# A change to a kernel

A Trainium2 kernel in raw Bass. Each change is traced through the code before it is run; then its result is given, and at the end why.

## The inputs

From the reference program:

~~~python
kernel_name = 'mk_vit_tower_postln_d2_tok_img1024_r4_f84a5c'
~~~

The reference program's inputs, by name, type and shape:

~~~text
x: float32 [16, 256, 256, 1]
L0_tok_Wa: float32 [1024, 1]
L0_tok_ba: float32 [1]
L0_tok_Wd1: float32 [3072, 3]
L0_tok_bd1: float32 [3]
L0_tok_Wd2: float32 [12288, 3]
L0_tok_bd2: float32 [3]
L0_tok_Wd3: float32 [49152, 3]
L0_tok_bd3: float32 [3]
L0_attn_Wq: float32 [256, 256]
L0_attn_bq: float32 [256]
L0_attn_Wk: float32 [256, 256]
L0_attn_bk: float32 [256]
L0_attn_Wv: float32 [256, 256]
L0_attn_bv: float32 [256]
L0_attn_Wo: float32 [256, 256]
L0_attn_bo: float32 [256]
L0_ffn_gate_w: float32 [256, 8]
L0_ffn_gate_b: float32 [8]
L0_ffn_w1: float32 [8, 256, 512]
L0_ffn_b1: float32 [8, 512]
L0_ffn_w2: float32 [8, 512, 256]
L0_ffn_b2: float32 [8, 256]
L1_attn_attn_circuit_params: float32 [16, 16]
L1_attn_ffn_circuit_params: float32 [16]
L1_attn_w1: float32 [1024, 16]
L1_attn_b1: float32 [1024]
L1_attn_w2: float32 [256, 1024]
L1_attn_b2: float32 [256]
L1_attn_gamma1: float32 [256]
L1_attn_beta1: float32 [256]
L1_attn_gamma2: float32 [256]
L1_attn_beta2: float32 [256]
L1_ffn_wg: float32 [256, 8]
L1_ffn_W1: float32 [8, 256, 1024]
L1_ffn_b1: float32 [8, 1024]
L1_ffn_W2: float32 [8, 1024, 256]
L1_ffn_b2: float32 [8, 256]
~~~

## The kernel

This version passes the check below. Parts that the changes do not touch are left out, as marked.

~~~python
import numpy as np
from contextlib import ExitStack
import concourse.bass as bass
from concourse import mybir
F32 = mybir.dt.float32
F32R = mybir.dt.float32r
BF16 = mybir.dt.bfloat16
I32 = mybir.dt.int32
U32 = mybir.dt.uint32
ALU = mybir.AluOpType
ACT = mybir.ActivationFunctionType
AX = mybir.AxisListType.X
P = 128
IMAGES, SEQ, D = 16, 256, 256
TOKENS = IMAGES * SEQ
TILES = TOKENS // P
TPI = SEQ // P
HEADS, HD = 16, 16
GROUPS, IPG, ROWS = 4, 4, 8
E = 8
# ... lines 21 to 25 left out
CAP = int(TOKENS / E * 1.25) + 1
# ... lines 27 to 36 left out
class Chain:
    def __init__(self, eng, sem):
        self.eng, self.sem, self.n = eng, sem, 0
    def link(self, ins):
        self.n += 1
        ins.then_inc(self.sem, 1)
        self.eng.wait_ge(self.sem, self.n)
    def run(self, ins):
        self.n += 1
        ins.then_inc(self.sem, 1)
    def reset(self):
        if self.n:
            self.eng.sem_inc(self.sem, -self.n)
        self.n = 0
class Semaphores:
# ... lines 52 to 56 left out
    def pair(self, name):
        return [self(f"{name}{u}") for u in range(2)]
# ... lines 59 to 64 left out
def tower(nc, a, out):
    ctx = ExitStack()
    def sb(name, shape, dt=F32):
        return ctx.enter_context(nc.sbuf_tensor(name, shape, dt))
    def sem(name):
        return ctx.enter_context(nc.semaphore(name))
    def dram(name, shape, dt=F32):
        return nc.dram_tensor(name, shape, dt, kind="Internal").ap()
    with ctx:
# ... lines 74 to 77 left out
        y1_d = dram("y1_d", (MOE1_TILES * P, D))
        ident = sb("ident", [P, P])
        before = sb("before", [P, P], BF16)
# ... lines 81 to 84 left out
        minus_half = sb("minus_half", [P, TPI])
# ... lines 86 to 89 left out
        gates1 = sb("gates1", [P, TILES, 1])
# ... lines 91 to 93 left out
        slot1 = sb("slot1", [P, TILES, 1], I32)
        s = {n: sem(n) for n in ("made", "dve_c", "act_c", "pool_c", "rows_out0", "rows_out1", "stored0", "stored1", "padded0", "padded1", "gathered0", "gathered1")}
        def constants():
            with nc.Block() as block:
                @block.gpsimd
                def _(pool):
# ... lines 100 to 111 left out
                    c.link(nc.gpsimd.memset(minus_half[:], -0.5))
                    c.reset()
        constants()
        tokenise(nc, a, h0_d, s)
        attention(nc, a, s, h0_d, h1_d, rows0_d, ident, before, ones, iota8, cnt, gates0, expert0, rank0, minus_half)
        experts(nc, a, s, 0, F0, MOE0_TILES, ACT.Relu, [f"L0_ffn_{n}" for n in ("w1", "b1", "w2", "b2")], rows0_d, y0_d, cnt,
                expert0, rank0, slot0, gates0, None, zeros, ident, iota8)
        middle(nc, a, s, h1_d, y0_d, h3_d, rows1_d, slot0, gates0, ident, before, ones, iota8, cnt, away1, expert1, rank1, minus_half)
        experts(nc, a, s, 1, F1, MOE1_TILES, ACT.Gelu, [f"L1_ffn_{n}" for n in ("W1", "b1", "W2", "b2")], rows1_d, y1_d, cnt,
                expert1, rank1, slot1, gates1, away1, zeros, ident, iota8, cap=CAP)
        finish(nc, a, s, h3_d, y1_d, out, slot1, gates1, minus_half)
def tokenise(nc, a, h0_d, s):
    ctx = ExitStack()
    x_v = a["x"].rearrange("(g b) (q r) w c -> g (b q) (r w c)", g=GROUPS, r=ROWS)
# ... lines 126 to 128 left out
    def sb(name, shape, dt=F32):
        return ctx.enter_context(nc.sbuf_tensor(name, shape, dt))
    sem = Semaphores(nc, ctx)
    with ctx:
        image = [sb(f"image{u}", [P, ROWS, D]) for u in range(2)]
# ... lines 134 to 151 left out
        back = [None, sb("back1", [P, HIGH[1], WIDE[1]]), sb("back2", [P, HIGH[2], WIDE[2]]), sb("back3", [P, HIGH[3], WIDE[3]])]
        rec = [sb(f"rec{u}", [P, ROWS, D]) for u in range(2)]
        sums = ctx.enter_context(nc.psum_tensor("sums", [P, 512], F32))
        loaded = [sem(f"image_loaded{u}") for u in range(2)]
        image_free = [sem(f"image_free{u}") for u in range(2)]
        params = sem("tok_params")
        made = sem("tok_made")
        analysed = [sem(f"analysed{u}") for u in range(2)]
        coefs_free = [sem(f"coefs_free{u}") for u in range(2)]
        parts = sem("parts")
        summed = sem("summed")
        shifted = sem("shifted")
        exped = sem("exped")
        rec_ready = [sem(f"rec_ready{u}") for u in range(2)]
        rec_stored = [sem(f"rec_stored{u}") for u in range(2)]
# ... lines 167 to 172 stand in the diff
                    for b in range(IPG):
# ... lines 174 to 181 stand in the diff
                        sp.sem_inc(rec_ready[u], -1)
                        sp.dma_start(h0_v[bass.ds(2 * g2 + u, 1)].rearrange("a p n -> p (a n)"),
                                     rec[u][:].rearrange("p r w -> p (r w)")).then_inc(rec_stored[u], 16)
                for u in range(2):
                    sp.wait_ge(rec_stored[u], 16)
                    sp.sem_inc(rec_stored[u], -16)
            @block.scalar
            def _(act):
                for b in range(IPG):
                    act.dma_start(weight[0][32 * b:32 * b + 32], a["L0_tok_Wa"].rearrange("(q n) k -> q (n k)", q=32)).then_inc(params, 16)
                for at, name in ((0, "L0_tok_ba"), (1, "L0_tok_bd1"), (4, "L0_tok_bd2"), (7, "L0_tok_bd3")):
                    k = a[name].shape[0]
                    act.dma_start(bias[:, at:at + k], a[name].rearrange("(o k) -> o k", o=1).broadcast_to([P, k])).then_inc(params, 16)
                for u in range(2):
                    act.wait_ge(image_free[u], 1)
                    act.sem_inc(image_free[u], -1)
                    act.dma_start(image[u][:].rearrange("p r w -> p (r w)"), x_v[2 + u]).then_inc(loaded[u], 16)
                with act.Fori(0, GROUPS):
# ... lines 200 to 203 left out
            def _(pool):
# ... lines 205 to 213 left out
                c.reset()
                for u in range(2):
                    pool.sem_inc(coefs_free[u], 1)
                with pool.Fori(0, GROUPS // 2):
                    for u in range(2):
                        pool.wait_ge(loaded[u], 16)
                        pool.sem_inc(loaded[u], -16)
                        pool.wait_ge(coefs_free[u], 1)
                        pool.sem_inc(coefs_free[u], -1)
                        src = image[u][:]
                        for l in (1, 2, 3):
                            r, w = HIGH[l - 1], WIDE[l]
                            pair = src.rearrange("p r (w two) -> p r w two", two=2)
                            lo, hi = split[:, 0, 0:r, 0:w], split[:, 1, 0:r, 0:w]
                            c.link(nc.gpsimd.tensor_tensor(lo, pair[:, :, :, 0], pair[:, :, :, 1], ALU.add))
                            c.link(nc.gpsimd.tensor_tensor(hi, pair[:, :, :, 0], pair[:, :, :, 1], ALU.subtract))
# ... lines 230 to 237 left out
                            src = low[u][l][:]
                        pool.sem_inc(analysed[u], 1)
                    c.reset()
            @block.tensor
            def _(pe):
                pe.wait_ge(made, 1)
                pe.sem_inc(made, -1)
                with pe.Fori(0, GROUPS):
# ... lines 246 to 249 left out
            def _(dve):
# ... lines 251 to 257 left out
                with dve.Fori(0, GROUPS // 2):
                    for u in range(2):
# ... lines 260 to 278 left out
                        c.link(nc.vector.tensor_reduce(top[:], three, axis=AX, op=ALU.max))
# ... lines 280 to 285 left out
                        c.link(nc.vector.tensor_reduce(total[:, 1:4], ethree, axis=AX, op=ALU.add))
# ... lines 287 to 317 left out
                    c.reset()
        sem.clear()
def variances(nc, dve, c, x, stats, moments, rstd, var_ok, rstd_ok):
    for t in range(TPI):
        (c.link if t == TPI - 1 else c.run)(nc.vector.bn_stats(stats[:, t, :], x[:, t, :]))
    for t in range(TPI):
        (c.link if t == TPI - 1 else c.run)(nc.vector.bn_aggr(moments[:, t, :], stats[:, t, :]))
    dve.sem_inc(var_ok, 1)
def inverse_root(nc, pool, c, minus_half, stats, moments, rstd, var_ok, rstd_ok):
    pool.wait_ge(var_ok, 1)
    pool.sem_inc(var_ok, -1)
    c.link(nc.gpsimd.tensor_scalar(rstd[:], moments[:, :, 1], EPS, None, ALU.add))
    c.link(nc.gpsimd.tensor_tensor(rstd[:], rstd[:], minus_half[:], ALU.pow))
    pool.sem_inc(rstd_ok, 1)
def normalise(nc, dve, c, x, to, stats, moments, rstd, var_ok, rstd_ok):
    dve.wait_ge(rstd_ok, 1)
    dve.sem_inc(rstd_ok, -1)
    for t in range(TPI):
        (c.link if t == TPI - 1 else c.run)(nc.vector.tensor_scalar(to[:, t, :], x[:, t, :], moments[:, t, 0:1], rstd[:, t:t + 1],
                                                                    ALU.subtract, ALU.mult))
def layer_norm(nc, dve, c, x, to, stats, moments, rstd, var_ok, rstd_ok):
    variances(nc, dve, c, x, stats, moments, rstd, var_ok, rstd_ok)
    normalise(nc, dve, c, x, to, stats, moments, rstd, var_ok, rstd_ok)
def attention(nc, a, s, h0_d, h1_d, rows0_d, ident, before, ones, iota8, cnt, gates0, expert0, rank0, minus_half):
    ctx = ExitStack()
    def sb(name, shape, dt=F32):
        return ctx.enter_context(nc.sbuf_tensor(name, shape, dt))
    sem = Semaphores(nc, ctx)
    pair = sem.pair
# ... lines 347 to 350 left out
    with ctx:
# ... lines 352 to 374 left out
        res = sb("res", [P, TPI, D])
        h1 = [sb(f"h1_{u}", [P, TPI, D]) for u in range(2)]
        h1T = sb("h1T", [P, 2, SEQ])
        stats, moments, rstd = sb("stats_a", [P, TPI, 6]), sb("moments_a", [P, TPI, 2]), sb("rstd_a", [P, TPI])
# ... lines 379 to 392 left out
        names = ("w_in b_in w_tr w_cp x_ok xt_ps xT_ok q_ps k_ps v_ps qh_ok kh_ok q_ok k_ok q_free k_free v_ok "
                 "q_out k_out s1_ok shift_ok sT_ps sT_ok sT_free sT_out s2_ok prob_ok quad_ok ot_ok on_ps att_ok "
                 "aT_ps aT_ok o_ps h1_pe h1_sp hT_ps hT_ok lg_ps away_ok ex_ok pick_ok rk_ps slot_ok s1_used xb_ok var_ok rstd_ok").split()
        q = {n: sem("a_" + n) for n in names}
        h1_out, x_in, x_free, xb_free = (pair("a_" + n) for n in ("h1_out", "x_in", "x_free", "xb_free"))
        stack_free, stack_in, shift_in = ([pair(f"a_{n}_{half}") for half in range(2)] for n in ("stack_free", "stack_in", "shift_in"))
        xr_in, xr_free, bank_free, av_free, ot_free, h1_free, vx_free = (pair("a_" + n) for n in
            ("xr_in", "xr_free", "bank_free", "av_free", "ot_free", "h1_free", "vx_free"))
        norm = (stats, moments, rstd, q["var_ok"], q["rstd_ok"])
        with nc.Block() as block:
            @block.sync
            def _(sp):
                for n in "qkvo":
                    sp.dma_start(raw[:], a[f"L0_attn_W{n}"].rearrange("(c p) d -> p c d", p=P)).then_inc(q["w_in"], 16)
# ... lines 407 to 417 left out
            def _(pe):
                for n in "qkvo":
                    pe.wait_ge(q["w_in"], 16)
                    pe.sem_inc(q["w_in"], -16)
# ... lines 422 to 478 left out
        with nc.Block() as block:
            @block.sync
            def _(sp):
# ... lines 482 to 510 left out
                def load(i, u):
                    sp.wait_ge(x_free[u], 1)
                    sp.sem_inc(x_free[u], -1)
                    sp.dma_start(x[u][:], h0_v[bass.ds(i, 1)].rearrange("a p t d -> (a p) t d")).then_inc(x_in[u], 16)
                def store(i, u):
                    sp.wait_ge(q["h1_sp"], 1)
                    sp.sem_inc(q["h1_sp"], -1)
                    sp.dma_start(h1_v[bass.ds(i, 1)].rearrange("a p t d -> (a p) t d"), h1[u][:]).then_inc(h1_out[u], 16)
                def residual(i, u):
                    sp.wait_ge(xr_free[u], 1)
                    sp.sem_inc(xr_free[u], -1)
                    sp.dma_start(xr[u][:], h0_v[bass.ds(i, 1)].rearrange("a p t d -> (a p) t d")).then_inc(xr_in[u], 16)
                turns(sp, idle | {"ld": load, "res": residual, "qk": qk, "st": stacks, "shift": shift_rows, "hT": store}, c)
            @block.gpsimd
            def _(pool):
# ... lines 526 to 534 left out
                def rk_(i, u):
                    pool.wait_ge(q["slot_ok"], 1)
                    pool.sem_inc(q["slot_ok"], -1)
                    for t in range(TPI):
                        for k in range(2):
                            pool.indirect_dma_start(
                                out=rows0_d, out_offset=bass.IndirectOffsetOnAxis(ap=row_i[u][:, t, k:k + 1], axis=0),
                                in_=h1[u][:, t, :], in_offset=None).then_inc(s["rows_out0"], 16)
# ... lines 543 to 551 left out
            def _(pe):
# ... lines 553 to 559 left out
                def xT_(i, u):
                    pe.wait_ge(x_in[u], 16)
                    pe.sem_inc(x_in[u], -16)
# ... lines 563 to 565 left out
                def qk(i, u):
                    pe.wait_ge(q["xT_ok"], 1)
                    pe.sem_inc(q["xT_ok"], -1)
# ... lines 569 to 657 left out
                def hT(i, u):
# ... lines 659 to 662 left out
                    turn(0, h1[u]).then_inc(q["hT_ps"], 1)
                def lg_(i, u):
                    pe.wait_ge(q["hT_ok"], 1)
                    pe.sem_inc(q["hT_ok"], -1)
# ... lines 667 to 686 left out
            def _(act):
# ... lines 688 to 694 left out
                def xT_(i, u):
# ... lines 696 to 700 left out
                    act.sem_inc(q["xT_ok"], 1)
                def qk(i, u):
                    for n, b, bias in (("q", 1, bq), ("k", 0, bk)):
# ... lines 704 to 707 left out
                        for o in range(2):
                            (c.link if o == 1 else c.run)(nc.scalar.activation(parts[n][:, 0, o, :], bank[b][:, o * SEQ:(o + 1) * SEQ], ACT.Identity,
                                                        bias=bias[:, o:o + 1]))
                        act.sem_inc(q[f"{n}h_ok"], 1)
# ... lines 712 to 742 left out
                def hT(i, u):
                    act.wait_ge(q["hT_ps"], 1)
                    act.sem_inc(q["hT_ps"], -1)
                    c.link(nc.scalar.activation(flat(h1T), bank[0][:], ACT.Copy))
                    act.sem_inc(bank_free[0], 1)
                    act.sem_inc(q["hT_ok"], 1)
                def lg_(i, u):
                    act.wait_ge(q["away_ok"], 1)
                    act.sem_inc(q["away_ok"], -1)
# ... lines 752 to 755 left out
            def _(dve):
# ... lines 757 to 762 left out
                def qk(i, u):
                    for n, b, bias in (("q", 1, bq), ("k", 0, bk)):
                        dve.wait_ge(q[f"{n}h_ok"], 1)
                        dve.sem_inc(q[f"{n}h_ok"], -1)
                        for o in range(2):
                            (c.link if o == 1 else c.run)(nc.vector.scalar_tensor_tensor(
# ... lines 769 to 772 left out
                def v_(i, u):
# ... lines 774 to 777 left out
                    for t in range(TPI):
                        (c.link if t == 1 else c.run)(nc.vector.tensor_tensor(
# ... lines 780 to 783 left out
                def p1(i, u, h):
                    dve.wait_ge(q["s1_ok"], 1)
                    dve.sem_inc(q["s1_ok"], -1)
                    ins = nc.vector.tensor_reduce(top[:, :, h], bank[2 + h % 2][:].rearrange("p (t s) -> p t s", t=TPI),
                                                  axis=AX, op=ALU.max)
# ... lines 789 to 799 left out
                def ot(i, u, k):
# ... lines 801 to 804 left out
                    for t in range(TPI):
                        (c.link if t == 1 else c.run)(nc.vector.tensor_tensor(
# ... lines 807 to 812 left out
                def out_(i, u):
# ... lines 814 to 817 left out
                    c.link(nc.vector.tensor_tensor(res[:].rearrange("p t d -> p (t d)"), bank[1][:],
# ... lines 819 to 821 left out
                    variances(nc, dve, c, res, *norm)
                def nrm(i, u):
                    dve.wait_ge(h1_free[u], 1)
                    dve.sem_inc(h1_free[u], -1)
                    normalise(nc, dve, c, res, h1[u], *norm)
                    dve.sem_inc(q["h1_pe"], 1)
                    dve.sem_inc(q["h1_sp"], 1)
                def lg_(i, u):
# ... lines 830 to 838 left out
                    dve.sem_inc(q["away_ok"], 1)
# ... lines 840 to 847 left out
                    c.link(nc.vector.tensor_reduce(den[:], ex[:], axis=AX, op=ALU.add))
                    c.link(nc.vector.reciprocal(den[:], den[:]))
                    c.link(nc.vector.tensor_tensor(gates0[:, bass.ds(TPI * i, TPI), :], ex[:, :, 0:2],
                                                   den[:].unsqueeze(2).to_broadcast([P, TPI, 2]), ALU.mult))
                def rk_(i, u):
# ... lines 853 to 860 left out
                    c.link(nc.vector.tensor_reduce(rank_f[:], prod[:], axis=AX, op=ALU.add))
# ... lines 862 to 864 left out
                    c.link(nc.vector.tensor_copy(rank0[:, bass.ds(TPI * i, TPI), :], rank_f[:]))
                    c.link(nc.vector.tensor_copy(expert0[:, bass.ds(TPI * i, TPI), :], idx_f[:]))
                turns(dve, idle | {"qk": qk, "v": v_, "p1": p1, "shift": shift_, "ot": ot, "out": out_, "nrm": nrm, "lg": lg_, "rk": rk_}, c)
        sem.clear()
def experts(nc, a, s, layer, width, count, act_fn, names, rows_d, y_d, cnt, expert, rank, slot, gates, away, zeros, ident, iota8,
# ... lines 870 to 873 left out
    def sb(name, shape, dt=F32):
        return ctx.enter_context(nc.sbuf_tensor(f"{name}_{layer}", shape, dt))
    sem = Semaphores(nc, ctx, f"_{layer}")
    pair = sem.pair
    K = slot.shape[2]
    with ctx:
        w1 = sb("w1", [P, E, 2, width])
        w2 = sb("w2", [P, E, width // P, D])
        b1, b2 = sb("b1", [P, E, width]), sb("b2", [P, E, D])
        x = [sb(f"ex{u}", [P, D]) for u in range(2)]
        xT = [sb(f"exT{u}", [P, 2, P]) for u in range(2)]
        h = sb("eh", [P, width])
        hT = sb("ehT", [P, width // P, P])
        y = [sb(f"ey{u}", [P, D]) for u in range(2)]
        kept, tiles, upto, last1, coef, base = (sb(n, [P, E]) for n in ("kept", "tiles", "upto", "last1", "coef", "base"))
        tiles_i = sb("tiles_i", [P, E], I32)
        tile_no = sb("tile_no", [P, maps])
        past = sb("past", [P, max(maps, TILES * K), E])
        tile_f = sb("tile_f", [P, maps])
        tile_expert, tile_row = sb("tile_expert", [P, maps], I32), sb("tile_row", [P, maps], I32)
        slot_f = sb("slot_f", [P, TILES, K])
        pad_f, pad_i = sb("pad_f", [P, E]), sb("pad_i", [P, E], I32)
        lane = sb("lane", [P, 1])
# ... lines 897 to 907 stand in the diff
            for step in STEPS:
                i = {"x2": n2, "g1": n1, "th": n1, "g2": n0}[step]
                if i is not None:
                    run[step](*i)
            c.reset()
        def turns(eng, run, c):
            steps(run, c, n2=(0, 0))
            steps(run, c, n2=(1, 1), n1=(0, 0))
            with eng.Fori(0, count // 2 - 1) as j:
                steps(run, c, n2=(2 * j + 2, 0), n1=(2 * j + 1, 1), n0=(2 * j, 0))
                steps(run, c, n2=(2 * j + 3, 1), n1=(2 * j + 2, 0), n0=(2 * j + 1, 1))
            steps(run, c, n1=(count - 1, 1), n0=(count - 2, 0))
            steps(run, c, n0=(count - 1, 1))
        idle = {k: (lambda *_: None) for k in STEPS}
        with nc.Block() as block:
            @block.sync
            def _(sp):
                c = Chain(sp, s["made"])
                def weights(e):
                    for to, src in ((w1[:, e], a[names[0]][e].rearrange("(c p) f -> p c f", p=P)),
# ... lines 928 to 940 stand in the diff
            def _(pool):
                c = Chain(pool, s["pool_c"])
                c.link(nc.gpsimd.iota(tile_no[:], pattern=[[1, maps]], base=0, channel_multiplier=0,
                                      allow_small_or_imprecise_dtypes=True))
                c.link(nc.gpsimd.iota(lane[:], pattern=[[0, 1]], base=0, channel_multiplier=1,
                                      allow_small_or_imprecise_dtypes=True))
                c.link(nc.gpsimd.memset(ones8[:], 1.0))
                pool.sem_inc(consts, 1)
                c.reset()
                pool.wait_ge(pads_ok, 1)
                pool.sem_inc(pads_ok, -1)
                for e in range(E):
                    pool.indirect_dma_start(out=rows_d, out_offset=bass.IndirectOffsetOnAxis(ap=pad_i[:, e:e + 1], axis=0),
                                            in_=zeros[:], in_offset=None).then_inc(s[f"padded{layer}"], 16)
                pool.wait_ge(s[f"padded{layer}"], 16 * E)
                pool.sem_inc(maps_act, 1)
                def g2(j, u):
                    pool.wait_ge(y_ok[u], 1)
                    pool.sem_inc(y_ok[u], -1)
                    pool.dma_start(y_d.rearrange("(t p) d -> t p d", p=P)[bass.ds(j, 1)].rearrange("a p d -> (a p) d"), y[u][:])\
                        .then_inc(s[f"stored{layer}"], 16)
                    pool.wait_ge(s[f"stored{layer}"], 16 * (j + 1))
                    pool.sem_inc(y_out[u], 16)
                turns(pool, idle | {"g2": g2}, c)
            @block.tensor
            def _(pe):
                c = Chain(pe, s["made"])
                pe.wait_ge(maps_pe, 1)
                pe.sem_inc(maps_pe, -1)
                def number(j):
                    return pe.value_load(tile_expert[0:1, bass.ds(j, 1)], min_val=0, max_val=E - 1)
                def x2(j, u):
                    pe.wait_ge(x_in[u], 16)
                    pe.sem_inc(x_in[u], -16)
# ... lines 975 to 978 left out
                    last.then_inc(xT_ps, 1)
                def g1(j, u):
                    e = number(j)
                    pe.wait_ge(w_ready, e + 1)
                    pe.sem_inc(w_seen, 1)
                    pe.wait_ge(xT_ok[u], 1)
                    pe.sem_inc(xT_ok[u], -1)
                    for b in range(FB):
                        pe.wait_ge(g_free[b], 1)
                        pe.sem_inc(g_free[b], -1)
                        for ch in range(2):
                            last = nc.tensor.matmul(bank[1 + b][:], xT[u][:, ch, :],
                                                    w1[:, bass.ds(e, 1), ch, 512 * b:512 * (b + 1)].rearrange("p a f -> p (a f)"),
                                                    start=ch == 0, stop=ch == 1)
                        last.then_inc(g_ps[b], 1)
                def g2(j, u):
# ... lines 995 to 997 left out
                    pe.wait_ge(hT_ok, 1)
                    pe.sem_inc(hT_ok, -1)
                    for f in range(width // P):
                        last = nc.tensor.matmul(bank[5][:, 0:D], hT[:, f, :],
                                                w2[:, bass.ds(e, 1), f, :].rearrange("p a d -> p (a d)"),
                                                start=f == 0, stop=f == width // P - 1)
                    last.then_inc(y_ps, 1)
                def th(j, u):
                    pe.wait_ge(h_ok, 1)
                    pe.sem_inc(h_ok, -1)
                    for b in range(FB):
                        pe.wait_ge(t_free[b], 1)
                        pe.sem_inc(t_free[b], -1)
# ... lines 1011 to 1015 left out
            def _(act):
                c = Chain(act, s["act_c"])
                if away is not None:
                    c.link(nc.scalar.activation(ex[:], away[:], ACT.Exp))
                    act.sem_inc(exps_ok, 1)
                act.sem_inc(x_bank, 1)
                act.sem_inc(hT_free, 1)
                for b in range(FB):
                    act.sem_inc(t_free[b], 1)
                for u in range(2):
                    act.sem_inc(xT_free[u], 1)
                act.wait_ge(maps_act, 2)
                act.sem_inc(maps_act, -2)
                def load(j, u):
                    first = act.value_load(tile_row[0:1, bass.ds(j, 1)], min_val=0, max_val=E * SLOTS - P)
                    act.dma_start(x[u][:], rows_d[bass.ds(first, P), :]).then_inc(x_in[u], 16)
                for u in range(2):
                    load(u, u)
                def x2(j, u):
                    act.wait_ge(xT_ps, 1)
                    act.sem_inc(xT_ps, -1)
                    act.wait_ge(xT_free[u], 1)
                    act.sem_inc(xT_free[u], -1)
                    c.link(nc.scalar.activation(xT[u][:].rearrange("p c s -> p (c s)"), bank[0][:, 0:2 * P], ACT.Copy))
                    for f in (x_bank, xT_ok[u]):
                        act.sem_inc(f, 1)
                    load(j + 2, u)
                def th(j, u):
                    act.wait_ge(hT_free, 1)
                    act.sem_inc(hT_free, -1)
                    for b in range(FB):
# ... lines 1047 to 1049 left out
                        act.sem_inc(t_free[b], 1)
                    act.sem_inc(hT_ok, 1)
                    act.sem_inc(h_free, 1)
                turns(act, idle | {"x2": x2, "th": th}, c)
                for u in range(2):
                    act.wait_ge(x_in[u], 16)
                    act.sem_inc(x_in[u], -16)
            @block.vector
            def _(dve):
                c = Chain(dve, s["dve_c"])
                dve.wait_ge(consts, 1)
                dve.sem_inc(consts, -1)
# ... lines 1062 to 1065 left out
                dve.sem_inc(pads_ok, 1)
# ... lines 1067 to 1075 left out
                c.link(nc.vector.tensor_reduce(tile_no[:], past[:, 0:maps], axis=AX, op=ALU.add))
# ... lines 1077 to 1079 left out
                c.link(nc.vector.tensor_reduce(tile_no[:], past[:, 0:maps], axis=AX, op=ALU.add))
                c.link(nc.vector.scalar_tensor_tensor(out=tile_row[:], in0=tile_f[:], scalar=float(P), in1=tile_no[:], op0=ALU.mult, op1=ALU.add))
                dve.sem_inc(maps_pe, 1)
                dve.sem_inc(maps_act, 1)
# ... lines 1084 to 1089 left out
                c.link(nc.vector.tensor_reduce(slot_f[:].rearrange("p t k -> p (t k)"), past[:, 0:n], axis=AX, op=ALU.add))
                if cap is None:
                    c.link(nc.vector.tensor_tensor(slot[:], slot_f[:], rank[:], ALU.add))
                else:
                    c.link(nc.vector.scalar_tensor_tensor(out=slot[:], in0=rank[:], scalar=float(cap - 1), in1=slot_f[:], op0=ALU.min, op1=ALU.add))
                    dve.wait_ge(exps_ok, 1)
                    dve.sem_inc(exps_ok, -1)
                    c.link(nc.vector.tensor_reduce(slot_f[:].rearrange("p t k -> p (t k)"), ex[:], axis=AX, op=ALU.add))
# ... lines 1098 to 1100 left out
                dve.sem_inc(h_free, 1)
                dve.sem_inc(y_bank, 1)
                for b in range(FB):
                    dve.sem_inc(g_free[b], 1)
                for u in range(2):
                    dve.sem_inc(y_out[u], 16)
                c.reset()
                def number(j):
                    return dve.value_load(tile_expert[0:1, bass.ds(j, 1)], min_val=0, max_val=E - 1)
                def g1(j, u):
                    e = number(j)
                    dve.wait_ge(h_free, 1)
                    dve.sem_inc(h_free, -1)
                    for b in range(FB):
                        dve.wait_ge(g_ps[b], 1)
                        dve.sem_inc(g_ps[b], -1)
                        c.link(nc.vector.tensor_tensor(h[:, 512 * b:512 * (b + 1)], bank[1 + b][:],
                                                       b1[:, bass.ds(e, 1), 512 * b:512 * (b + 1)].rearrange("p a f -> p (a f)"), ALU.add))
                        dve.sem_inc(g_free[b], 1)
                    dve.sem_inc(xT_free[u], 1)
                    dve.sem_inc(h_ok, 1)
                def g2(j, u):
                    e = number(j)
                    dve.wait_ge(y_ps, 1)
                    dve.sem_inc(y_ps, -1)
                    dve.wait_ge(y_out[u], 16)
                    dve.sem_inc(y_out[u], -16)
                    c.link(nc.vector.tensor_tensor(y[u][:], bank[5][:, 0:D], b2[:, bass.ds(e, 1), :].rearrange("p a f -> p (a f)"), ALU.add))
                    for f in (y_bank, hT_free, y_ok[u]):
                        dve.sem_inc(f, 1)
                turns(dve, idle | {"g1": g1, "g2": g2}, c)
        sem.clear()
def middle(nc, a, s, h1_d, y0_d, h3_d, rows1_d, slot0, gates0, ident, before, ones, iota8, cnt, away1, expert1, rank1, minus_half):
    ctx = ExitStack()
    def sb(name, shape, dt=F32):
        return ctx.enter_context(nc.sbuf_tensor(name, shape, dt))
    sem = Semaphores(nc, ctx)
    pair = sem.pair
# ... lines 1139 to 1143 left out
    with ctx:
# ... lines 1145 to 1153 left out
        hin = [sb(f"hin{u}", [P, TPI, D]) for u in range(2)]
        yin = [sb(f"yin{u}", [P, TPI, 2, D]) for u in range(2)]
        si = [sb(f"si{u}", [P, TPI, 2], I32) for u in range(2)]
        h2 = [sb(f"h2_{u}", [P, TPI, D]) for u in range(2)]
        n_, ar, cs, c0, c1, run_ = (sb(n, [P, TPI * D]) for n in ("turnsn", "arg", "cosv", "cos_rest", "cos_first", "prods"))
        sum_ = sb("sum_", [P, TPI, D])
# ... lines 1160 to 1166 left out
        norms = [(sb(f"stats_m{k}", [P, TPI, 6]), sb(f"moments_m{k}", [P, TPI, 2]), sb(f"rstd_m{k}", [P, TPI])) for k in range(2)]
# ... lines 1168 to 1172 left out
        names = ("w_in setup tr_ps tr_cp consts sin_in sin_ok cos_in masks_ok mask_free q_ok qT_ps qT_ok hT_ps hT_ok "
                 "f_ps h3_pe h3_sp h3T_ps h3T_ok lg_ps pick_ok rk_ps row_ok qs_free b0 b5 b6 b7").split()
        q = {n: sem("m_" + n) for n in names}
        h_in, h_free, y_in, y_free, si_ok, h3_out, h3_free, bf = (
            pair("m_" + n) for n in ("h_in", "h_free", "y_in", "y_free", "si_ok", "h3_out", "h3_free", "bf"))
        norm0, norm1 = ((*norms[k], sem(f"m_var_ok{k}"), sem(f"m_rstd_ok{k}")) for k in range(2))
        with nc.Block() as block:
            @block.sync
            def _(sp):
                sp.dma_start(w1n[:], a["L1_attn_w1"].rearrange("(c p) k -> p c k", p=P)).then_inc(q["w_in"], 16)
                sp.dma_start(b1n[:], a["L1_attn_b1"].rearrange("(c p) -> p c", p=P), allow_slow_non_contiguous=True).then_inc(q["w_in"], 16)
                sp.dma_start(w2n[:], a["L1_attn_w2"].rearrange("(c p) k -> p c k", p=P)).then_inc(q["w_in"], 16)
                sp.dma_start(wg[:], a["L1_ffn_wg"].rearrange("(c p) e -> p c e", p=P)).then_inc(q["w_in"], 16)
                for n, t in (("b2", b2), ("gamma1", g1), ("beta1", be1), ("gamma2", g2), ("beta2", be2)):
                    sp.dma_start(t[:], a[f"L1_attn_{n}"].rearrange("(o d) -> o d", o=1).broadcast_to([P, D])).then_inc(q["w_in"], 16)
                sp.wait_ge(q["w_in"], 16 * 9)
            @block.gpsimd
            def _(pool):
# ... lines 1191 to 1199 left out
                pool.sem_inc(q["consts"], 1)
                c.reset()
            @block.vector
            def _(dve):
                c = Chain(dve, s["dve_c"])
                dve.wait_ge(q["consts"], 1)
                dve.sem_inc(q["consts"], -1)
                dve.wait_ge(q["w_in"], 16 * 9)
# ... lines 1208 to 1215 left out
            def _(pe):
# ... lines 1217 to 1222 left out
                for half in range(4):
                    if half == 0:
                        pe.wait_ge(q["w_in"], 16 * 9)
# ... lines 1226 to 1262 left out
        with nc.Block() as block:
            @block.sync
            def _(sp):
                c = Chain(sp, s["made"])
                def load(i, u):
                    sp.wait_ge(h_free[u], 1)
                    sp.sem_inc(h_free[u], -1)
                    sp.dma_start(hin[u][:], h1_v[bass.ds(i, 1)].rearrange("a p t d -> (a p) t d")).then_inc(h_in[u], 16)
                def T(i, u):
                    sp.wait_ge(q["h3_sp"], 1)
                    sp.sem_inc(q["h3_sp"], -1)
                    sp.dma_start(h3_v[bass.ds(i, 1)].rearrange("a p t d -> (a p) t d"), h3[u][:]).then_inc(h3_out[u], 16)
                turns(sp, idle | {"load": load, "T": T}, c)
            @block.gpsimd
            def _(pool):
                c = Chain(pool, s["pool_c"])
                def gather(i, u):
                    pool.wait_ge(y_free[u], 1)
                    pool.sem_inc(y_free[u], -1)
                    c.link(nc.gpsimd.tensor_copy(si[u][:], slot0[:, bass.ds(TPI * i, TPI), :]))
                    for t in range(TPI):
                        for k in range(2):
                            pool.indirect_dma_start(out=yin[u][:, t, k, :], out_offset=None, in_=y0_d,
                                                    in_offset=bass.IndirectOffsetOnAxis(ap=si[u][:, t, k:k + 1], axis=0))\
                                .then_inc(s["gathered0"], 16)
                def Y(i, u):
                    pool.wait_ge(s["gathered0"], 64 * (i + 1))
                    pool.sem_inc(y_in[u], 1)
                def A1(i, u):
                    inverse_root(nc, pool, c, minus_half, *norm0)
# ... lines 1293 to 1297 left out
                def B(i, u):
                    inverse_root(nc, pool, c, minus_half, *norm1)
                def scatter(i, u):
                    pool.wait_ge(q["row_ok"], 1)
                    pool.sem_inc(q["row_ok"], -1)
                    for t in range(TPI):
                        pool.indirect_dma_start(out=rows1_d, out_offset=bass.IndirectOffsetOnAxis(ap=row_i[u][:, t, :], axis=0),
                                                in_=h3[u][:, t, :], in_offset=None).then_inc(s["rows_out1"], 16)
# ... lines 1306 to 1310 left out
                turns(pool, idle | {"rel": rel, "gather": gather, "Y": Y, "A1": A1, "A2": A2, "B1": B, "scatter": scatter, "P1": A1, "B2": B}, c)
            @block.tensor
            def _(pe):
                c = Chain(pe, s["made"])
                def F1(i, u):
# ... lines 1316 to 1324 left out
                    for b in range(4):
# ... lines 1326 to 1330 left out
                        last.then_inc(q["hT_ps"], 1)
                def F2(i, u):
                    pe.wait_ge(q["b5"], 1)
                    pe.sem_inc(q["b5"], -1)
                    pe.wait_ge(q["hT_ok"], 4)
                    pe.sem_inc(q["hT_ok"], -4)
# ... lines 1337 to 1372 left out
            def _(act):
# ... lines 1374 to 1384 left out
                def F1(i, u):
# ... lines 1386 to 1391 left out
                    for b in range(4):
                        act.wait_ge(q["hT_ps"], 1)
                        act.sem_inc(q["hT_ps"], -1)
                        c.link(nc.scalar.activation(hT[:, 2 * b:2 * b + 2].rearrange("p c s -> p (c s)"), bank[1 + b % 2][:], ACT.Relu))
                        act.sem_inc(bf[b % 2], 1)
                        act.sem_inc(q["hT_ok"], 1)
# ... lines 1398 to 1410 left out
            def _(dve):
# ... lines 1412 to 1415 left out
                for u in range(2):
                    for f in (h_free, y_free, h3_free):
                        dve.sem_inc(f[u], 1)
                def reduce_turns(src, w):
                    shape = src.shape
# ... lines 1421 to 1423 left out
                    c.link(nc.vector.tensor_scalar(v(n_), src, float(1 / TWO_PI), 0.25, ALU.mult, ALU.add))
                    c.link(nc.vector.tensor_scalar(v(n_), v(n_), MAGIC, -MAGIC, ALU.add, ALU.add))
                    c.link(nc.vector.scalar_tensor_tensor(out=v(ar), in0=v(n_), scalar=-C1, in1=src, op0=ALU.mult, op1=ALU.add))
# ... lines 1427 to 1430 left out
                def A1(i, u):
                    dve.wait_ge(h_in[u], 16)
                    dve.sem_inc(h_in[u], -16)
                    dve.wait_ge(y_in[u], 1)
                    dve.sem_inc(y_in[u], -1)
                    for k in range(2):
                        for t in range(TPI):
                            g = gates0[:, bass.ds(TPI * i + t, 1), k:k + 1].rearrange("p a k -> p (a k)")
                            c.link(nc.vector.scalar_tensor_tensor(out=sum_[:, t, :], in0=yin[u][:, t, k, :], scalar=g,
                                                                  in1=(hin[u] if k == 0 else sum_)[:, t, :], op0=ALU.mult, op1=ALU.add))
                    dve.sem_inc(h_free[u], 1)
                    dve.sem_inc(y_free[u], 1)
                    variances(nc, dve, c, sum_, *norm0)
                def A2(i, u):
                    normalise(nc, dve, c, sum_, h2[u], *norm0)
                    reduce_turns(h2[u][:], TPI * D)
                    dve.sem_inc(q["sin_in"], 1)
                def P1(i, u):
# ... lines 1449 to 1454 left out
                    c.link(nc.vector.tensor_tensor(flat(sum_), run_[:], flat(h2[u]), ALU.add))
                    variances(nc, dve, c, sum_, *norm0)
                def P2(i, u):
                    normalise(nc, dve, c, sum_, x1[u], *norm0)
# ... lines 1459 to 1476 left out
                def B1(i, u):
# ... lines 1478 to 1482 left out
                    variances(nc, dve, c, r2, *norm1)
                def B2(i, u):
                    normalise(nc, dve, c, r2, r3, *norm1)
# ... lines 1486 to 1488 left out
                    variances(nc, dve, c, r3, *norm1)
                def B3(i, u):
                    dve.wait_ge(h3_free[u], 1)
                    dve.sem_inc(h3_free[u], -1)
                    normalise(nc, dve, c, r3, h3[u], *norm1)
                    dve.sem_inc(q["h3_pe"], 1)
                    dve.sem_inc(q["h3_sp"], 1)
                def D_(i, u):
# ... lines 1497 to 1508 left out
                    c.link(nc.vector.tensor_tensor(away1[:, bass.ds(TPI * i, TPI), :], lg[:], best[:, :, 0:1].to_broadcast([P, TPI, E]), ALU.subtract))
                    c.link(nc.vector.tensor_copy(expert1[:, bass.ds(TPI * i, TPI), :], idx_f[:]))
                def R(i, u):
# ... lines 1512 to 1518 left out
                    c.link(nc.vector.tensor_reduce(rank_f[:], prod[:], axis=AX, op=ALU.add))
                    c.link(nc.vector.scalar_tensor_tensor(out=row_i[u][:], in0=idx_f[:], scalar=float(SLOTS), in1=rank_f[:],
                                                          op0=ALU.mult, op1=ALU.add))
                    dve.sem_inc(q["row_ok"], 1)
                    c.link(nc.vector.tensor_copy(rank1[:, bass.ds(TPI * i, TPI), :], rank_f[:]))
                turns(dve, idle | {"A1": A1, "A2": A2, "B1": B1, "B2": B2, "B3": B3, "P1": P1, "P2": P2, "Q": Q, "D": D_, "R": R}, c)
        sem.clear()
def finish(nc, a, s, h3_d, y1_d, out, slot1, gates1, minus_half):
    ctx = ExitStack()
    def sb(name, shape, dt=F32):
        return ctx.enter_context(nc.sbuf_tensor(name, shape, dt))
    sem = Semaphores(nc, ctx, "_f")
    pair = sem.pair
    h3_v = h3_d.rearrange("(i t p) d -> i p t d", t=TPI, p=P)
    out_v = out.rearrange("i (t p) d -> i p t d", p=P)
    with ctx:
        hin = [sb(f"last_h{u}", [P, TPI, D]) for u in range(2)]
        yin = [sb(f"last_y{u}", [P, TPI, D]) for u in range(2)]
# ... lines 1537 to 1545 stand in the diff
                with sp.Fori(0, IMAGES // 2) as j:
                    for u in range(2):
                        sp.wait_ge(h_free[u], 1)
                        sp.sem_inc(h_free[u], -1)
                        sp.dma_start(hin[u][:], h3_v[bass.ds(2 * j + u, 1)].rearrange("a p t d -> (a p) t d")).then_inc(h_in[u], 16)
            @block.scalar
            def _(act):
                for u in range(2):
                    act.sem_inc(h_free[u], 1)
                    act.sem_inc(y_free[u], 1)
                    act.sem_inc(r_out[u], 16)
                with act.Fori(0, IMAGES // 2) as j:
                    for u in range(2):
                        act.wait_ge(r_ok[u], 1)
                        act.sem_inc(r_ok[u], -1)
                        act.dma_start(out_v[bass.ds(2 * j + u, 1)].rearrange("a p t d -> (a p) t d"), res[u][:]).then_inc(r_out[u], 16)
                for u in range(2):
                    act.wait_ge(r_out[u], 16)
                    act.sem_inc(r_out[u], -16)
# ... lines 1565 to 1604 stand in the diff
    import concourse.bacc as bacc
    from concourse.bass_utils import run_bass_kernel_spmd
    nc = bacc.Bacc("TRN2", target_bir_lowering=False, num_devices=1)
    arrays, a = {}, {}
    for name, value in inputs.items():
        arrays[f"in_{name}"] = np.ascontiguousarray(value)
        a[name] = nc.dram_tensor(f"in_{name}", arrays[f"in_{name}"].shape, F32, kind="ExternalInput").ap()
    out = nc.dram_tensor("out_tower", _OUT, F32, kind="ExternalOutput").ap()
    tower(nc, a, out)
    return run_bass_kernel_spmd(nc, [arrays], core_ids=[0]).results[0]["out_tower"]
~~~

## The check

Each version is built for the chip and then run in the instruction-level simulator with its race detector on. The run must end, and the outputs must be finite and agree with the reference within bounds. A version can fail by a data race, a semaphore race, a deadlock, NaN or inf, wrong values, a read of memory that it has not written, or a refusal by the build. The simulator fills memory that was never written with NaN and refuses most reads of bytes that still belong to an earlier tile. The race detector takes semaphore waits and drains, with what follows from them, as order. Queue order serves between TensorE's matmuls and transposes, except in the row-tile case below; on another engine it does not order a compute instruction's write after an earlier compute instruction's read, whatever the distance. It also counts as data races, when nothing orders them, two engines on one PSUM bank and 32-partition quadrant, reads included; two matmuls from different row tiles of one tiling mode into one bank and quadrant; and two Pool instructions in which different Q7 cores both read or both write the same 16 partitions, the cores being counted from each operand's start partition. A wait on an engine's compute instruction covers its earlier compute instructions. Most reads of SBUF or PSUM bytes last written under another tensor's name are refused, padding included.

## Change 1, to the kernel above

~~~diff
--- before.py
+++ after.py
@@ -167,6 +167,8 @@
         with nc.Block() as block:
             @block.sync
             def _(sp):
+                for u in range(2):
+                    sp.dma_start(image[u][:].rearrange("p r w -> p (r w)"), x_v[u]).then_inc(loaded[u], 16)
                 n = 0
                 for l, name in ((3, "L0_tok_Wd1"), (2, "L0_tok_Wd2"), (1, "L0_tok_Wd3")):
                     src = a[name].rearrange("(s q n) k -> q s (n k)", s=3, q=32)
@@ -174,8 +176,6 @@
                         dst = weight[l][32 * b:32 * b + 32].rearrange("p (s n) k -> p s (n k)", s=3)
                         sp.dma_start(dst, src).then_inc(params, 16)
                         n += 1
-                for u in range(2):
-                    sp.dma_start(image[u][:].rearrange("p r w -> p (r w)"), x_v[u]).then_inc(loaded[u], 16)
                 with sp.Fori(0, GROUPS // 2) as g2:
                     for u in range(2):
                         sp.wait_ge(rec_ready[u], 1)
@@ -897,11 +897,11 @@
         ones8 = sb("ones8", [P, E])
         ex = sb("exps", [P, TILES, E]) if away is not None else None
         bank = [ctx.enter_context(nc.psum_tensor(f"ebank{i}_{layer}", [P, 512], F32)) for i in range(8)]
-        w_ready, w_seen, consts, pads_ok, maps_pe, maps_dve, maps_act, xT_ps, hT_ps, y_ps, h_ok, hT_ok, h_free, hT_free, exps_ok, away_ok, y_free_all = (
-            sem("e" + n) for n in ("w_ready", "w_seen", "consts", "pads_ok", "maps_pe", "maps_dve", "maps_act", "xT_ps", "hT_ps", "y_ps",
+        w_in, w_ready, w_seen, consts, pads_ok, maps_pe, maps_dve, maps_act, xT_ps, hT_ps, y_ps, h_ok, hT_ok, h_free, hT_free, exps_ok, away_ok, y_free_all = (
+            sem("e" + n) for n in ("w_in", "w_ready", "w_seen", "consts", "pads_ok", "maps_pe", "maps_dve", "maps_act", "xT_ps", "hT_ps", "y_ps",
                                    "h_ok", "hT_ok", "h_free", "hT_free", "exps_ok", "away_ok", "y_free_all"))
-        w_in, x_in, xT_ok, xT_free, g_ps, g_free, t_free, y_ok, y_out = (
-            pair("e" + n) for n in ("w_in", "x_in", "xT_ok", "xT_free", "g_ps", "g_free", "t_free", "y_ok", "y_out"))
+        x_in, xT_ok, xT_free, g_ps, g_free, t_free, y_ok, y_out = (
+            pair("e" + n) for n in ("x_in", "xT_ok", "xT_free", "g_ps", "g_free", "t_free", "y_ok", "y_out"))
         x_bank, y_bank, t_ps = sem("ex_bank"), sem("ey_bank"), pair("et_ps")
         STEPS = ["g1", "x2", "g2", "th"]
         def steps(run, c, n2=None, n1=None, n0=None):
@@ -928,13 +928,11 @@
                                     (b1[:, e], a[names[1]][e:e + 1, :].broadcast_to([P, width])),
                                     (w2[:, e], a[names[2]][e].rearrange("(c p) f -> p c f", p=P)),
                                     (b2[:, e], a[names[3]][e:e + 1, :].broadcast_to([P, D]))):
-                        sp.dma_start(to, src).then_inc(w_in[e % 2], 16)
-                weights(0)
+                        sp.dma_start(to, src).then_inc(w_in, 16)
                 for e in range(E):
-                    if e + 1 < E:
-                        weights(e + 1)
-                    sp.wait_ge(w_in[e % 2], 64)
-                    sp.sem_inc(w_in[e % 2], -64)
+                    weights(e)
+                    sp.wait_ge(w_in, 64)
+                    sp.sem_inc(w_in, -64)
                     sp.sem_inc(w_ready, 1)
                 c.reset()
             @block.gpsimd
@@ -1537,9 +1535,9 @@
         si = [sb(f"last_si{u}", [P, TPI, 1], I32) for u in range(2)]
         sum_ = [sb(f"last_sum{u}", [P, TPI, D]) for u in range(2)]
         res = [sb(f"last_res{u}", [P, TPI, D]) for u in range(2)]
-        stats, moments, rstd = sb("stats_f", [P, TPI, 6]), sb("moments_f", [P, TPI, 2]), sb("rstd_f", [P, TPI])
         h_in, h_free, y_in, y_free, r_ok, r_out = (pair(n) for n in ("h_in", "h_free", "y_in", "y_free", "r_ok", "r_out"))
-        var_ok, rstd_ok = (sem(n) for n in ("var_ok", "rstd_ok"))
+        norms = [(sb(f"stats_f{u}", [P, TPI, 6]), sb(f"moments_f{u}", [P, TPI, 2]), sb(f"rstd_f{u}", [P, TPI]),
+                  sem(f"var_ok{u}"), sem(f"rstd_ok{u}")) for u in range(2)]
         with nc.Block() as block:
             @block.sync
             def _(sp):
@@ -1565,40 +1563,62 @@
             @block.gpsimd
             def _(pool):
                 c = Chain(pool, s["pool_c"])
-                with pool.Fori(0, IMAGES // 2) as j:
+                def gather(i, u):
+                    pool.wait_ge(y_free[u], 1)
+                    pool.sem_inc(y_free[u], -1)
+                    c.link(nc.gpsimd.tensor_copy(si[u][:], slot1[:, bass.ds(TPI * i, TPI), :]))
+                    for t in range(TPI):
+                        pool.indirect_dma_start(out=yin[u][:, t, :], out_offset=None, in_=y1_d,
+                                                in_offset=bass.IndirectOffsetOnAxis(ap=si[u][:, t, :], axis=0)).then_inc(s["gathered1"], 16)
+                def gathered(i, u):
+                    pool.wait_ge(s["gathered1"], 16 * TPI * (i + 1))
+                    pool.sem_inc(y_in[u], 1)
+                gather(0, 0)
+                gathered(0, 0)
+                gather(1, 1)
+                c.reset()
+                with pool.Fori(0, IMAGES // 2 - 1) as j:
                     for u in range(2):
-                        i = 2 * j + u
-                        pool.wait_ge(y_free[u], 1)
-                        pool.sem_inc(y_free[u], -1)
-                        c.link(nc.gpsimd.tensor_copy(si[u][:], slot1[:, bass.ds(TPI * i, TPI), :]))
-                        for t in range(TPI):
-                            pool.indirect_dma_start(out=yin[u][:, t, :], out_offset=None, in_=y1_d,
-                                                    in_offset=bass.IndirectOffsetOnAxis(ap=si[u][:, t, :], axis=0)).then_inc(s["gathered1"], 16)
-                        pool.wait_ge(s["gathered1"], 16 * TPI * (i + 1))
-                        pool.sem_inc(y_in[u], 1)
-                        inverse_root(nc, pool, c, minus_half, stats, moments, rstd, var_ok, rstd_ok)
+                        inverse_root(nc, pool, c, minus_half, *norms[u])
+                        gathered(2 * j + u + 1, 1 - u)
+                        gather(2 * j + u + 2, u)
                     c.reset()
+                inverse_root(nc, pool, c, minus_half, *norms[0])
+                gathered(IMAGES - 1, 1)
+                inverse_root(nc, pool, c, minus_half, *norms[1])
+                c.reset()
             @block.vector
             def _(dve):
                 c = Chain(dve, s["dve_c"])
-                with dve.Fori(0, IMAGES // 2) as j:
-                    for u in range(2):
-                        i = 2 * j + u
-                        dve.wait_ge(h_in[u], 16)
-                        dve.sem_inc(h_in[u], -16)
-                        dve.wait_ge(y_in[u], 1)
-                        dve.sem_inc(y_in[u], -1)
-                        for t in range(TPI):
-                            g = gates1[:, bass.ds(TPI * i + t, 1), :].rearrange("p a k -> p (a k)")
-                            c.link(nc.vector.scalar_tensor_tensor(out=sum_[u][:, t, :], in0=yin[u][:, t, :], scalar=g,
-                                                                  in1=hin[u][:, t, :], op0=ALU.mult, op1=ALU.add))
-                        dve.sem_inc(h_free[u], 1)
-                        dve.sem_inc(y_free[u], 1)
-                        dve.wait_ge(r_out[u], 16)
-                        dve.sem_inc(r_out[u], -16)
-                        layer_norm(nc, dve, c, sum_[u], res[u], stats, moments, rstd, var_ok, rstd_ok)
-                        dve.sem_inc(r_ok[u], 1)
+                def add(i, u):
+                    dve.wait_ge(h_in[u], 16)
+                    dve.sem_inc(h_in[u], -16)
+                    dve.wait_ge(y_in[u], 1)
+                    dve.sem_inc(y_in[u], -1)
+                    for t in range(TPI):
+                        g = gates1[:, bass.ds(TPI * i + t, 1), :].rearrange("p a k -> p (a k)")
+                        (c.link if t == TPI - 1 else c.run)(nc.vector.scalar_tensor_tensor(
+                            out=sum_[u][:, t, :], in0=yin[u][:, t, :], scalar=g, in1=hin[u][:, t, :], op0=ALU.mult, op1=ALU.add))
+                    dve.sem_inc(h_free[u], 1)
+                    dve.sem_inc(y_free[u], 1)
+                    variances(nc, dve, c, sum_[u], *norms[u])
+                def end(i, u):
+                    dve.wait_ge(r_out[u], 16)
+                    dve.sem_inc(r_out[u], -16)
+                    normalise(nc, dve, c, sum_[u], res[u], *norms[u])
+                    dve.sem_inc(r_ok[u], 1)
+                add(0, 0)
+                c.reset()
+                with dve.Fori(0, IMAGES // 2 - 1) as j:
+                    add(2 * j + 1, 1)
+                    end(2 * j, 0)
+                    add(2 * j + 2, 0)
+                    end(2 * j + 1, 1)
                     c.reset()
+                add(IMAGES - 1, 1)
+                end(IMAGES - 2, 0)
+                end(IMAGES - 1, 1)
+                c.reset()
         sem.clear()
 _OUT = (IMAGES, SEQ, D)
 def kernel(**inputs):
~~~

### Trace

1. Hunks in order.
 - tokenise, SP: the two `sp.dma_start(image[u]..., x_v[u])` move ahead of the `weight` loads. Touches `image`, `loaded`, and by position `params`.
 - experts, names: `w_in` turns from a pair into one semaphore.
 - experts, SP: the weight loads of expert e+1 are no longer issued ahead. Touches `w_in`, `w_ready`, `w1`, `b1`, `w2`, `b2`.
 - finish, allocations: `stats`, `moments`, `rstd`, `var_ok`, `rstd_ok` become two sets in `norms`.
 - finish, Pool: `gather`, `gathered` and `inverse_root` are software-pipelined. Touches `si`, `yin`, `gathered1`, `y_free`, `y_in`, `norms`.
 - finish, Vector: `add` and `end` are split, with `add` one image ahead. Touches `sum_`, `res`, `hin`, `yin`, `r_out`, `r_ok`.

2. Does an early image load land in a buffer still in use? These are the first writes to `image[0]` and `image[1]` in `tokenise`, and the source `x_v` is an input. Pool reads only after `pool.wait_ge(loaded[u], 16)`. The later loads on the scalar queue wait on `image_free[u]`, then load `x_v[2 + u]`, so `loaded[u]` counts one transfer at a time. `n` still starts at 0 before the weight loop and is incremented there only. The consumers of `params` are left out, but a DMA's completion is counted on its own semaphore. The Trainium skill (DMA: Bandwidth & Descriptors) says DMAs on one queue are unordered in completion, and the move takes away no order that `params` gives.

3. The unpacking in experts: the first tuple has `w_in` plus 17 others, 18 targets, and the strings are 11 on the first line and 7 on the second, also 18. The pair tuple has 8 targets and 8 strings. The generated names do not repeat, `"ew_in"` having left the pair list.

4. The single `w_in`. For e=0, four transfers each add 16, `sp.wait_ge(w_in, 64)` needs all four in full, then −64, then `w_ready` becomes 1. Only then is `weights(1)` issued. Can increments of two experts meet one wait? No: none of expert 1's transfers exists before the decrement. The last trip e=7 brings `w_ready` to 8. PE's `pe.wait_ge(w_ready, e + 1)` tops out at 8, so it is met. Each expert writes its own slice `w1[:, e]` and the like, so no slice is overwritten while read. SP waits only on its own transfers, hence no cycle. The Vector read of `b1` follows `g_ps[b]`, which PE raises after that wait.

5. finish, allocations. `variances`, `inverse_root` and `normalise` each end in the five parameters `stats, moments, rstd, var_ok, rstd_ok`; each `norms[u]` tuple has those five in that order. The shapes equal the former ones. Growth per partition is one more set, 48 + 16 + 8 bytes before padding, which is small. Two more semaphores exist in this stage.

6. Pool prologue. The scalar engine gives `y_free[0]=y_free[1]=1`. `gather(0, 0)` takes `y_free[0]`, writes `si[0]` with a link (`pool_c`=1), issues two gathers. `gathered(0, 0)` waits 32 and sets `y_in[0]`. `gather(1, 1)` takes `y_free[1]`, links at 2. `c.reset()` takes 2 off, all of it waited for already.

7. Pool loop, `IMAGES // 2 - 1` = 7 trips.
 - j=0,u=0: inverse root of image 0, wait 16·2·2=64 for image 1, `y_in[1]`, then `gather(2, 0)`.
 - u=1: inverse root of image 1, wait 96 for image 2, `y_in[0]`, `gather(3, 1)`.
 - j=3: waits 32·8=256 and 32·9=288, gathers 8 and 9.
 - j=6: waits 448 and 480, gathers 14 and 15.
 Afterwards come root 14, wait 512, root 15. Images 0 to 15 are each gathered and announced once.
 Can `gathered1` be filled by the next image's transfers, the hazard the DMA page warns of? Each `gathered(i+1)` precedes `gather(i+2)`, so at the wait only images through i+1 have been issued and the target is their whole sum. Closed.

8. `si` and `yin` reuse. `gather(2, 0)` rewrites `si[0]`, last read by image 0's gathers, which `gathered(0, 0)` waited out. It overwrites `yin[0]` after `y_free[0]`, raised by `add(0, 0)` behind the link on the last tile's add. Closed for every i by the same two waits.

9. Vector by hand. `add(0, 0)`: `h_in[0]`, `y_in[0]`, two adds, `h_free[0]`, `y_free[0]`, variances, `var_ok0`. j=0: `add(1, 1)`, `end(0, 0)`, `add(2, 0)`, `end(1, 1)`. j=6: `add(13)`, `end(12)`, `add(14)`, `end(13)`. Tail: `add(15, 1)`, `end(14, 0)`, `end(15, 1)`. All 16 images are added and ended, parity matching u.

10. Is there a cycle between Pool and Vector? `add(1, 1)` needs `y_in[1]`, which Pool raises after root 0, which needs `var_ok0` from `add(0, 0)`: already given. Root 1 needs `var_ok1` from `add(1, 1)`; before it Pool only needs `y_free[0]` for `gather(2, 0)`, also given by `add(0, 0)`. `end(0, 0)` needs `rstd_ok0`, raised. `add(2, 0)` needs `y_in[0]` after root 1, whose `var_ok1` is already raised. At the tail, `add(15, 1)` needs root 14, then `gathered(15)`; root 14 needs `add(14, 0)`, done in j=6. No cycle. `end` needs `r_out[u]`, initially 16 and afterwards from the store of image i−2, whose `r_ok` came from an earlier `end`.

11. Are the statistics overwritten early? `add(2, 0)` writes `stats_f0`, `moments_f0` and `sum_[0]` on Vector. Pool's read of `moments_f0` for image 0 ended before `rstd_ok0`, waited for in `end(0, 0)`. Vector's own reads in `normalise` end in a link, and the chain count covers the unlinked t=0 instruction. Pool's rewrite of `rstd_f0` for image 2 waits on `var_ok0`, raised after `end(0, 0)`. With one set, `add(1, 1)` before `end(0, 0)` would have collided; the second set removes that.

12. The weakened link in `add`: `(c.link if t == TPI - 1 else c.run)`. t=0 and t=1 write separate halves of `sum_[u]` and read separate halves of the inputs, so neither needs the other. `bn_stats` follows the link at count 2. The Trainium skill (VectorE: DVE Perf Modes) says the pipeline flush does not make a same-engine read after write safe; here the link's semaphore wait does it. All operands start at partition 0, so its quadrant hang does not arise.

13. Semaphore counts. `var_ok0` cannot reach 2, since `add(2, 0)` follows `end(0, 0)`, which follows Pool's decrement. `rstd_ok0` is taken in `end` before the next root. `y_in[0]` for image 2 follows `gather(2, 0)`, which waited on `y_free[0]`, after Vector's decrement. Both loop bodies start at chain count 0 and reset after linked work: Pool has 3 links per u, 6 in all; Vector ends on `normalise`'s link. `h_in` and `h_free` alternate per buffer as the SP loop expects.

14. Weighing: no fault is met. The riskiest new access is `add(2 * j + 2, 0)` rewriting `sum_[0]` and `moments_f0` while Pool and the previous normalise use that set; `dve.wait_ge(rstd_ok, 1)` and the link at the end of `normalise` in `end(2 * j, 0)` close it. The left-out consumers of `params` are a small remainder. The forecast is that the version passes.

Verdict before the run: it passes the check (chance of passing: 93 in 100).

### Result

The version passed the check.

## Why change 1 passed

A near version deadlocked:

~~~text
DeadlockException: Deadlock detected!
simulate(): machine quiescent with 6 timeline(s) still parked — deadlock:
  Core 0: PL waits for an instruction of its own.
  The program has branches, so an instruction said to be still to come may never run.
  Core 0: PL is stuck at I-10976 (TensorTensor, kernel.py:330): pool_c (Sem103) is 1 and must be >= 3. PL I-10974 (TensorScalarPtr, kernel.py:329) adds 1 on each pass of its loop, and PL is stuck in that loop at I-10976; 9 more instructions would add to it; PL I-11032 (EventSemaphore, just after kernel.py:1571) has lowered it.
[cut]
~~~

From that version to this one:

~~~diff
--- before.py
+++ after.py
@@ -1577,4 +1577,5 @@
                 gathered(0, 0)
                 gather(1, 1)
+                c.reset()
                 with pool.Fori(0, IMAGES // 2 - 1) as j:
                     for u in range(2):
@@ -1608,4 +1609,5 @@
                     dve.sem_inc(r_ok[u], 1)
                 add(0, 0)
+                c.reset()
                 with dve.Fori(0, IMAGES // 2 - 1) as j:
                     add(2 * j + 1, 1)
~~~

`Chain` keeps its count in Python, so each wait emitted inside a loop carries a fixed number, while the semaphore moves on every pass. The code itself supplies the rule: a body that ends in `c.reset()` must begin with `c.n` at 0, or the subtraction removes more than one pass adds.

The change put `gather(0, 0)` and `gather(1, 1)` before Pool's loop, two links. The `c.reset()` after them takes those two off, so the body's six links wait for 1 to 6 and its reset removes 6.

Without that line the body's waits are 3 to 8 and its reset subtracts 8. The first pass reaches 8 and falls to 0. On the second pass the first `inverse_root` instruction raises `pool_c` to 1 and the next must see 3. The near run says this: `pool_c (Sem103) is 1 and must be >= 3`, stuck at I-10976 after I-10974, with I-11032 having lowered it.

Vector has the same shape: `add(0, 0)` counts 6 and its body 16, so without its reset 22 would be removed and the second pass's first linked wait would be 8 against 2. The printed message does not show that stall; by the code it would follow if Vector's reset alone were missing.

On a chip. No chip run of this version is shown, and a pass in the simulator leaves that open.

The trace in hindsight. The forecast was right. Step 13 decided it with "Both loop bodies start at chain count 0 and reset after linked work", after step 6 had counted Pool's two prologue links; the near run confirms what happens when Pool's count is not 0. The recount agrees: 18 names in the first unpacking, 8 in the second, gather targets 32 to 512, 7 trips, 6 Pool links per pass. The pass settles the doubts on statistics reuse, the Pool and Vector hand-offs and the early image loads within the simulator. Step 2 depended on left-out lines for `image_free` and the consumers of `params`, which it said only of `params`.

To carry over. When a software pipeline moves linked work in front of a loop, check that the Python-side chain count is back at 0 on entry, on each engine, because the loop's waits are fixed numbers and its reset must remove exactly what one pass adds.
